# A change to a kernel

A Trainium2 kernel in Tile for eight cores. Each change is traced through the code before it is run; then its result is given, and at the end why.

## The inputs

From the reference program:

~~~python
kernel_name = 'mk_perceiver_d1_seqx_r2_171e0f'
~~~

The reference program's inputs, by name, type and shape, before any split over the cores:

~~~text
x: bfloat16 [16, 64, 512]
ctx_1024: bfloat16 [16, 1601, 512]
L0_xattn_Wq: bfloat16 [512, 512]
L0_xattn_Wk: bfloat16 [512, 512]
L0_xattn_Wv: bfloat16 [512, 512]
L0_xattn_Wp: bfloat16 [512, 512]
L0_xattn_bp: bfloat16 [512]
L0_attn_Wq: bfloat16 [512, 512]
L0_attn_bq: bfloat16 [512]
L0_attn_Wk: bfloat16 [512, 512]
L0_attn_bk: bfloat16 [512]
L0_attn_Wv: bfloat16 [512, 512]
L0_attn_bv: bfloat16 [512]
L0_attn_Wo: bfloat16 [512, 512]
L0_attn_bo: bfloat16 [512]
L0_ffn_W_fc: bfloat16 [2048, 512]
L0_ffn_W_proj: bfloat16 [512, 2048]
~~~

## The kernel

This version passes the check below.

~~~python
from fractions import Fraction
import ml_dtypes
import numpy as np
import concourse.bass as bass
from concourse import mybir
from concourse.kernels.custom_comms.operand import DstId, remote_transfer
from concourse.libnrt import CoreAddress, get_dma_mask_from_physical, logical_to_physical_core_id
from concourse.masks import make_identity
B3 = ("core_a", "core_b", "hbm")
BF = mybir.dt.bfloat16
F32 = mybir.dt.float32
AF = mybir.ActivationFunctionType
OP = mybir.AluOpType
NH, HD, D, NQ, NK, NB = 16, 32, 512, 64, 1601, 2
FF = 2048
EPS = 1e-5
SC = HD ** -0.5
SUM_RANGE = 1e13
def input_shard_spec():
    return {"x": (B3, None, None), "ctx_1024": (B3, None, None)}
def lif_thresholds(beta=Fraction(9, 10), thr=Fraction(1), steps=5):
    pieces = [(None, None, Fraction(0), Fraction(0), 0)]
    for _ in range(steps):
        new = []
        for lo, hi, a, c, n in pieces:
            cuts = [lo]
            if a > 0:
                t = (thr - c) / a
                if (lo is None or t > lo) and (hi is None or t < hi):
                    cuts.append(t)
            cuts.append(hi)
            for l, h in zip(cuts, cuts[1:]):
                fired = (a > 0 and l is not None and a * l + c >= thr) or (a == 0 and c > thr)
                a2, c2 = beta * a + 1, beta * c - (thr if fired else 0)
                t = (thr - c2) / a2
                if (l is None or t > l) and (h is None or t < h):
                    new.append((l, t, a2, c2, n))
                    new.append((t, h, a2, c2, n + 1))
                else:
                    new.append((l, h, a2, c2, n + (l is not None and a2 * l + c2 >= thr)))
        pieces = new
    out = []
    for (_, h, _, _, n), (l, _, _, _, m) in zip(pieces, pieces[1:]):
        assert h == l and m >= n
        out += [float(h)] * (m - n)
    assert len(out) == steps and pieces[0][4] == 0
    return out
def tables():
    bf = ml_dtypes.bfloat16
    bias = -(2.0 ** np.linspace(-4.0, -0.3, NH))[:, None] * np.arange(NQ)[None, :]
    E = np.repeat(np.exp(bias).reshape(2, 2, 4, NQ).transpose(1, 3, 0, 2).reshape(128, 8)[:, :, None], HD, axis=2).astype(bf)
    ind = np.zeros((4, 128), bf)
    ali = np.zeros((4, 4, 2, NQ), bf)
    for half in range(2):
        a = np.stack([np.stack([bias[4 * (2 * gh + half) + r] for gh in range(2)]) for r in range(4)]) / SC
        hi = a.astype(bf)
        ali[half], ali[2 + half] = hi, (a - hi.astype(np.float64)).astype(bf)
        ind[half, half * 64:half * 64 + 64] = ind[2 + half, half * 64:half * 64 + 64] = 1
    sel = np.zeros((128, 2, NQ), bf)
    for r in range(4):
        for gh in range(2):
            sel[32 * r + gh, gh, :] = 1
    return {"E": E, "ind": ind, "ali": ali, "sel": sel}
def kernel(tc, ins, outs):
    nc = tc.nc
    PS = bass.MemoryType.PSUM
    x, ctx = ins["x"], ins["ctx_1024"]
    cf = ctx.rearrange("b s d -> (b s) d")
    xf = x.rearrange("b s d -> (b s) d")
    taus = lif_thresholds()
    consts = tables()
    with (
        tc.tile_pool(name="w", bufs=1) as wp,
        tc.tile_pool(name="work", bufs=1) as wk,
        tc.tile_pool(name="pt", bufs=3) as ptp,
        tc.tile_pool(name="pm", bufs=3, space=PS) as pm,
        tc.tile_pool(name="pa", bufs=1, space=PS) as pa,
    ):
        nc.scalar.preload_act_table_set("natural_log_exp_and_others")
        def wload(name, shape=(128, 4, 512)):
            return wp.tile(list(shape), BF, name=name)
        yT = wload("yT", (128, 4, NB * NK + 14))
        ytail = wload("ytail", (128, 4, 16))
        x_all = wload("x_all", (128, 512))
        x_row = wload("x_row", (128, 2, 512))
        Wk, Wv, Wq, Wp = (wload(n) for n in ("Wk", "Wv", "Wq", "Wp"))
        aq, ak, av, ao = (wload(n) for n in ("aqT", "akT", "avT", "aoT"))
        fc = wload("fcT", (128, 4, FF))
        pj = wload("pjT", (128, 16, 512))
        bor, bvE = wload("bor", (64, 512)), wload("bvE", (128, 8, HD))
        bq, bk = (wload(n, (128, 4)) for n in ("bq", "bk"))
        E, ind, ali, sel = (wload(n, c.shape) for n, c in consts.items())
        def natural(w):
            return w.rearrange("(k p) e -> p k e", p=128)
        def tr(out, in_):
            nc.sync.dma_start_transpose(out=out, in_=in_)
        def ytr(a, b):
            tr(yT[:, :, a:b], cf[a:b, :])
        wk_in = natural(ins["L0_xattn_Wk"])
        nc.scalar.dma_start(out=Wk[:, :, 0:256], in_=wk_in[:, :, 0:256])
        ytr(0, 256)
        nc.scalar.dma_start(out=Wk[:, :, 256:512], in_=wk_in[:, :, 256:512])
        ytr(256, 512)
        nc.scalar.dma_start(out=x_all[:], in_=xf)
        nc.scalar.dma_start(out=Wv[:], in_=natural(ins["L0_xattn_Wv"]))
        ytr(512, 1024)
        nc.scalar.dma_start(out=Wq[:], in_=natural(ins["L0_xattn_Wq"]))
        for a, b in ((1024, 1616), (1616, 2128), (2128, 2640), (2640, 3200)):
            ytr(a, b)
        tr(ytail[:], cf[3186:3202, :])
        nc.gpsimd.tensor_copy(yT[:, :, 3200:3202], ytail[:, :, 14:16])
        nc.sync.dma_start(out=Wp[:], in_=natural(ins["L0_xattn_Wp"]))
        nc.sync.dma_start(out=x_row[0:64], in_=x.rearrange("b s d -> s b d"))
        for b in range(2):
            nc.sync.dma_start(out=x_row[64:128, b, :], in_=ins["L0_xattn_bp"][:].partition_broadcast(64))
        nc.sync.dma_start(out=bor[:], in_=ins["L0_attn_bo"][:].partition_broadcast(64))
        for t, (n, c) in zip((E, ind, ali, sel), consts.items()):
            nc.sync.dma_start(out=t[:], in_=nc.inline_tensor(c, name="tbl_" + n)[:])
        with nc.allow_non_contiguous_dma(reason="small bias columns"):
            for t, n in ((bq, "bq"), (bk, "bk")):
                nc.sync.dma_start(out=t[:], in_=ins["L0_attn_" + n].rearrange("(k p) -> p k", p=128))
        for h in range(2):
            for a in range(2):
                c0 = (2 * a + h) * 128
                nc.sync.dma_start(out=bvE[h * 64:(h + 1) * 64, a * 4:(a + 1) * 4, :],
                                  in_=ins["L0_attn_bv"][c0:c0 + 128].partition_broadcast(64).rearrange("p (r d) -> p r d", r=4))
        nc.gpsimd.tensor_mul(bvE[:], bvE[:], E[:])
        for t, n in ((aq, "Wq"), (ak, "Wk"), (av, "Wv"), (ao, "Wo")):
            tr(t[:], ins["L0_attn_" + n][:, :])
        for i in range(4):
            tr(fc[:, :, i * 512:(i + 1) * 512], ins["L0_ffn_W_fc"][i * 512:(i + 1) * 512, :])
        for i in range(4):
            tr(pj[:, i * 4:(i + 1) * 4, :], ins["L0_ffn_W_proj"][:, i * 512:(i + 1) * 512])
        ident = wload("ident", (128, 128))
        make_identity(nc, ident[:])
        twice = wload("twice", (128, 64))
        for h in range(2):
            nc.gpsimd.tensor_copy(twice[h * 64:(h + 1) * 64, :], ident[h * 64:(h + 1) * 64, h * 64:(h + 1) * 64])
        ones = wload("ones", (128, 32))
        nc.gpsimd.memset(ones[:], 1.0)
        epsc = wp.tile([128, 1], F32, name="epsc")
        nc.gpsimd.memset(epsc[:], EPS)
        negm = wload("negm", (128, 4, 32))
        nc.gpsimd.memset(negm[:], 0.0)
        def mm(shape, dtype=F32, tag="mm"):
            return pm.tile(list(shape), dtype, tag=tag, name=tag)
        turn = [""]
        def wtile(shape, dtype, tag):
            tag = tag + turn[0]
            return wk.tile(list(shape), dtype, tag=tag, name=tag)
        def ln_apply_T(X, mv, n, tag, then=lambda: None):
            rs = wtile([n, 2], F32, "rs")
            nc.scalar.activation(rs[:, 0:1], mv[:, 1:2], AF.Ln, bias=epsc[:n, :])
            nc.scalar.activation(rs[:, 1:2], rs[:, 0:1], AF.Exp, scale=-0.5)
            xn = wtile([n, 512], BF, "xn" + tag)
            shared = turn[0] == "1" and tag == "c"
            if shared:
                nm = wtile([n, 1], F32, "nm")
                nc.vector.tensor_scalar(nm[:], mv[:, 0:1], rs[:, 1:2], -1.0, OP.mult, OP.mult)
                nc.scalar.activation(xn[:, 0:256], X[0], AF.Identity, bias=nm[:], scale=rs[:, 1:2])
            for c in range(int(shared), 2):
                nc.vector.tensor_scalar(xn[:, c * 256:(c + 1) * 256], X[c], mv[:, 0:1], rs[:, 1:2], OP.subtract, OP.mult)
            then()
            yield
            tp = mm([128, 4, n], BF)
            for k in range(4):
                nc.tensor.transpose(tp[:, k, :], xn[:, k * 128:(k + 1) * 128], ident[:n, :n])
            xT = wtile([128, 4, n], BF, "xT" + tag)
            nc.vector.tensor_copy(xT[:], tp[:])
            return xT
        def recip(out, in_, tag):
            l = wtile([128, 256], F32, tag)
            nc.scalar.activation(l[:], in_, AF.Ln)
            nc.scalar.activation(out, l[:], AF.Exp, scale=-1.0)
        KT = wload("KT", (128, 4, NK))
        V = wload("V", (128, 13, 512))
        QT = wload("QT", (128, 4, 128))
        res = [wload("res%d" % b, (128, 256)) for b in range(2)]
        def kproj(b, c):
            k0 = b * NK + c * 512
            k1 = min(k0 + 512, (b + 1) * NK)
            parts = [(k0, k1)] if b or c else [(0, 256), (256, 512)]
            for g2 in ((0, 1), (2, 3)):
                for a, e in parts:
                    for g in g2:
                        p = mm([128, 512])
                        for k in range(4):
                            nc.tensor.matmul(p[:, :e - a], lhsT=Wk[:, k, g * 128:(g + 1) * 128], rhs=yT[:, k, a:e], start=k == 0, stop=k == 3)
                        (nc.scalar.copy if g == 3 else nc.vector.tensor_copy)(KT[:, g, a - b * NK:e - b * NK], p[:, :e - a])
                        yield
        def vproj(b, t):
            k0 = b * NK + t * 128
            n = min(128, (b + 1) * NK - k0)
            p = mm([128, 512])
            for k in range(4):
                nc.tensor.matmul(p[:n, :], lhsT=yT[:, k, k0:k0 + n], rhs=Wv[:, k, :], start=k == 0, stop=k == 3)
            (nc.scalar.copy if t % 2 else nc.vector.tensor_copy)(V[:n, t, :], p[:n, :])
        def scores(b, ts):
            sc = pa.tile([128, 4, 512], F32, tag="sc", name="sc")
            for i, t in enumerate(ts):
                k0 = t * 128
                n = min(128, NK - k0)
                for g in range(4):
                    for r in range(4):
                        nc.tensor.matmul(sc[:n, r, i * 256 + g * 64:i * 256 + g * 64 + 64], lhsT=KT[r * 32:(r + 1) * 32, g, k0:k0 + n],
                                         rhs=QT[r * 32:(r + 1) * 32, g, b * 64:(b + 1) * 64], start=True, stop=True, tile_position=(r * 32, 0))
            n = min(128, NK - ts[0] * 128)
            pt = ptp.tile([128, 4, 512], BF, tag="pt", name="pt")
            w = 256 * len(ts)
            nc.scalar.activation(pt[:n, :, :w], sc[:n, :, :w], AF.Exp, scale=SC)
            if len(ts) == 1:
                return pt, pt
            ps = ptp.tile([128, 4, 256], BF, tag="ps", name="ps")
            nc.vector.tensor_add(ps[:], pt[:, :, 0:256], pt[:, :, 256:512])
            if ts[0] % 4 == 0:
                half.append(ps)
                return pt, None
            return pt, (half.pop(), ps)
        def pv(b, ts, pts, acc):
            pt, ps = pts
            for i, t in enumerate(ts):
                n = min(128, NK - t * 128)
                last = t == 12
                for g in range(4):
                    for r in range(4):
                        h = 4 * g + r
                        nc.tensor.matmul(acc[r * 32:(r + 1) * 32, g * 64:(g + 1) * 64], lhsT=V[:n, t, h * 32:(h + 1) * 32],
                                         rhs=pt[:n, r, i * 256 + g * 64:i * 256 + (g + 1) * 64], start=t == 0 and g == 0, stop=last,
                                         tile_position=(0, r * 32), skip_group_check=True)
            if last:
                owed.append(ps)
            for s in owed:
                m = n if s is ps else 128
                for r in range(4):
                    nc.tensor.matmul(acc[r * 32:(r + 1) * 32, 256:512], lhsT=ones[:m, :], rhs=s[:m, r, 0:256],
                                     start=False, stop=s is ps, tile_position=(0, r * 32), skip_group_check=True)
            owed.clear()
            if ps and t == 11:
                owed.extend(ps)
            elif ps and not last:
                both = ptp.tile([128, 4, 256], BF, tag="ps2", name="ps2")
                nc.vector.tensor_add(both[:], ps[0][:], ps[1][:])
                owed.append(both)
        accs, half, owed, fill, flag_value = {}, [], [], [], []
        bad = wp.tile([128, 1], BF, name="bad")
        nc.gpsimd.memset(bad[:], 0.0)
        flag = wp.tile([1, 1], mybir.dt.int32, name="flag")
        def xattn(b):
            pend = None
            for c in range(7):
                ts = [2 * c, 2 * c + 1] if c < 6 else [12]
                if b == 0 and c < 2:
                    yield from kproj(0, c)
                elif c % 2 == 0 and (b or c > 2):
                    yield from kproj(b, c // 2)
                if b == 0 and c == 0:
                    pro = prologue()
                    for t in range(4):
                        next(pro, None)
                        vproj(b, t)
                elif b or c > 1:
                    for t in ts:
                        vproj(b, t)
                        yield
                pt = scores(b, ts)
                if pend:
                    if b not in accs:
                        accs[b] = pa.tile([128, 512], F32, tag="acc", name="acc")
                    pv(b, *pend, accs[b])
                yield c == 6 or None
                pend = (ts, pt)
            pv(b, *pend, accs[b])
            yield
        def xattn_max(b):
            nm = wtile([64, 4, 32], BF, "nm")
            nc.vector.memset(nm[:], 0.0)
            part = wtile([64, 4], F32, "part")
            for g in range(4):
                for r in range(4):
                    for j in range(4):
                        w = min(512, NK - j * 512)
                        p = mm([64, 512])
                        nc.tensor.matmul(p[:, :w], lhsT=QT[r * 32:(r + 1) * 32, g, b * 64:(b + 1) * 64], rhs=KT[r * 32:(r + 1) * 32, g, j * 512:j * 512 + w],
                                         start=True, stop=True, tile_position=(r * 32, 0))
                        nc.vector.tensor_reduce(part[:, j:j + 1], p[:, :w], mybir.AxisListType.X, OP.max)
                    nc.vector.tensor_reduce(nm[:, r, g:g + 1], part[:], mybir.AxisListType.X, OP.max, negate=True)
            mp = mm([128, 64], BF)
            nc.tensor.transpose(mp[:], nm[:].rearrange("q r c -> q (r c)"), ident[:64, :64])
            mT = wtile([128, 64], BF, "nmT")
            nc.vector.tensor_copy(mT[:], mp[:])
            qb, mb = (wtile([128, 4, 4, 64], BF, n) for n in ("qb", "mb"))
            nc.vector.memset(qb[:], 0.0)
            for r in range(4):
                nc.vector.tensor_copy(qb[r * 32:(r + 1) * 32, :, r, :], QT[r * 32:(r + 1) * 32, :, b * 64:(b + 1) * 64])
            nc.vector.tensor_tensor(mb[:], ident[:].rearrange("p (r c) -> p c r", r=4)[:, 0:4, :].unsqueeze(3).to_broadcast([128, 4, 4, 64]),
                                    mT[:].unsqueeze(1).unsqueeze(1).to_broadcast([128, 4, 4, 64]), OP.mult)
            one = wtile([128, 128], BF, "one")
            nc.vector.memset(one[:], 1.0)
            sums = pa.tile([128, 512], F32, tag="acc", name="acc")
            vals = [mm([128, 2, 256]) for _ in range(2)]
            for c in range(7):
                ts = [2 * c, 2 * c + 1] if c < 6 else [12]
                sc = pa.tile([128, 4, 512], F32, tag="sc", name="sc")
                for i, t in enumerate(ts):
                    n = min(128, NK - t * 128)
                    for g in range(4):
                        out = sc[:n, g, i * 256:(i + 1) * 256]
                        nc.tensor.matmul(out, lhsT=KT[:, g, t * 128:t * 128 + n], rhs=qb[:, g, :, :].rearrange("p r q -> p (r q)"), start=True, stop=False)
                        nc.tensor.matmul(out, lhsT=one[:, :n], rhs=mb[:, g, :, :].rearrange("p r q -> p (r q)"), start=False, stop=True)
                pt = ptp.tile([128, 4, 512], BF, tag="pt", name="pt")
                w = 256 * len(ts)
                nc.scalar.activation(pt[:n, :, :w], sc[:n, :, :w], AF.Exp, scale=SC)
                for i, t in enumerate(ts):
                    for g in range(4):
                        nc.tensor.matmul(vals[g // 2][:, g % 2, :], lhsT=V[:n, t, g * 128:(g + 1) * 128], rhs=pt[:n, g, i * 256:(i + 1) * 256],
                                         start=t == 0 and g % 2 == 0, stop=t == 12, skip_group_check=True)
                    for r in range(4):
                        nc.tensor.matmul(sums[r * 32:(r + 1) * 32, 256:512], lhsT=ones[:n, :], rhs=pt[:n, :, i * 256 + r * 64:i * 256 + (r + 1) * 64],
                                         start=t == 0, stop=t == 12, tile_position=(0, r * 32), skip_group_check=True)
            acc = wtile([128, 512], F32, "accs")
            nc.vector.tensor_copy(acc[:, 256:512], sums[:, 256:512])
            for r in range(4):
                for g in range(4):
                    nc.vector.tensor_copy(acc[r * 32:(r + 1) * 32, g * 64:(g + 1) * 64], vals[g // 2][r * 32:(r + 1) * 32, g % 2, r * 64:(r + 1) * 64])
            accs[b] = acc
        def prologue():
            st = wtile([128, 6], F32, "st")
            nc.vector.bn_stats(st[:], x_all[:])
            mv = wtile([128, 2], F32, "mv")
            nc.vector.bn_aggr(mv[:], st[:])
            xT = yield from ln_apply_T([x_all[:, 0:256], x_all[:, 256:512]], mv, 128, "a")
            yield
            p = mm([128, 4, 128])
            for g in range(4):
                for k in range(4):
                    nc.tensor.matmul(p[:, g, :], lhsT=Wq[:, k, g * 128:(g + 1) * 128], rhs=xT[:, k, :], start=k == 0, stop=k == 3)
            nc.vector.tensor_copy(QT[:], p[:])
            yield
        def two_banks(n, w):
            t = pa.tile([128, 4, 512], F32, tag="sc", name="sc")
            return [t[:n, i, 0:w] for i in range(2)]
        def out_proj(aT, W, add, split, banks=None):
            w = 512 // split
            X = banks or [mm([64, w])[:] for _ in range(split)]
            st = wtile([64, split, 6], F32, "st2")
            for c in range(split):
                nc.tensor.matmul(X[c], lhsT=twice[:], rhs=add[:, c * w:(c + 1) * w], start=True, stop=False)
            yield
            for c in range(split):
                for g in range(4):
                    nc.tensor.matmul(X[c], lhsT=aT[:, g, :], rhs=W[:, g, c * w:(c + 1) * w], start=False, stop=g == 3)
                nc.vector.bn_stats(st[:, c, :], X[c])
            mv = wtile([64, 2], F32, "mv2")
            nc.vector.bn_aggr(mv[:], st[:].rearrange("p a b -> p (a b)"))
            return [X[c * split // 2][:, c * 256 % w:c * 256 % w + 256] for c in range(2)] + X, mv
        def v4(ap):
            return ap.rearrange("p (g q) -> p g q", g=4)
        def tail(b, redo=False):
            acc = accs[b]
            aT = wtile([128, 4, 64], BF, "aT")
            rec = wtile([128, 256], F32, "rec")
            recip(rec[:], acc[:, 256:512], "lns")
            nc.vector.tensor_tensor(aT[:], v4(acc[:, 0:256]), v4(rec[:]), OP.mult)
            if not redo:
                ext = wtile([128, 2], F32, "ext")
                nc.vector.tensor_reduce(ext[:, 0:1], acc[:, 256:512], mybir.AxisListType.X, OP.max)
                nc.vector.tensor_reduce(ext[:, 1:2], acc[:, 256:512], mybir.AxisListType.X, OP.min)
                nc.vector.scalar_tensor_tensor(bad[:], ext[:, 0:1], SUM_RANGE, bad[:], OP.is_gt, OP.add)
                nc.vector.scalar_tensor_tensor(bad[:], ext[:, 1:2], 1.0 / SUM_RANGE, bad[:], OP.is_lt, OP.add)
            x1, mv = yield from out_proj(aT, Wp, x_row[:, b, :], 1, two_banks(64, 512)[:1] if b else None)
            x1s = wtile([64, 512], F32, "x1s")
            xhl = wtile([128, 512], BF, "xhl")
            n1 = yield from ln_apply_T(x1, mv, 64, "b", lambda: (nc.scalar.copy if b else nc.vector.tensor_copy)(x1s[:], x1[2]))
            nc.gpsimd.tensor_add(x1s[:], x1s[:], bor[:])
            nc.gpsimd.tensor_copy(xhl[0:64, :], x1s[:])
            nc.gpsimd.tensor_sub(xhl[64:128, :], x1s[:], xhl[0:64, :])
            yield
            qk = []
            for w, bias, nm in ((aq, bq, "q2"), (ak, bk, "k2")):
                p = mm([128, 4, 64])
                for g in range(4):
                    for k in range(4):
                        nc.tensor.matmul(p[:, g, :], lhsT=w[:, k, g * 128:(g + 1) * 128], rhs=n1[:, k, :], start=k == 0, stop=k == 3)
                t = wtile([128, 4, 64], BF, nm)
                nc.vector.tensor_tensor(t[:], p[:], bias[:].unsqueeze(2).to_broadcast([128, 4, 64]), OP.add)
                qk.append(t)
            yield
            sq = pa.tile([128, 4, 512], F32, tag="sc", name="sc")
            for r in range(4):
                nc.tensor.matmul(sq[:, r, 0:128], lhsT=ind[:], rhs=ali[:, r, :, :], start=True, stop=False, skip_group_check=True)
            for g in range(4):
                for r in range(4):
                    h0 = (g % 2) * 64
                    nc.tensor.matmul(sq[h0:h0 + 64, r, (g // 2) * 64:(g // 2) * 64 + 64], lhsT=qk[0][r * 32:(r + 1) * 32, g, :], rhs=qk[1][r * 32:(r + 1) * 32, g, :],
                                     start=False, stop=True, tile_position=(r * 32, h0), skip_group_check=True)
            nc.vector.tensor_reduce(negm[:, :, 0:2], sq[:, :, 0:128].rearrange("p r (c k) -> p r c k", c=2), mybir.AxisListType.X, OP.max, negate=True)
            p = mm([128, 256])
            for k in range(4):
                for b2 in range(2):
                    nc.tensor.matmul(p[b2 * 64:(b2 + 1) * 64, :], lhsT=n1[:, k, :], rhs=av[:, k, :].rearrange("p (a b e) -> p b a e", a=2, b=2)[:, b2],
                                     start=k == 0, stop=k == 3, tile_position=(0, b2 * 64), skip_group_check=True)
            v2, v2f = wtile([128, 8, HD], BF, "v2"), wtile([128, 8, HD], F32, "v2f")
            nc.vector.tensor_tensor(v2f[:], p[:].rearrange("p (h d) -> p h d", h=8), E[:], OP.mult)
            nc.gpsimd.tensor_add(v2[:], v2f[:], bvE[:])
            yield
            mp = mm([128, 128], BF)
            nc.tensor.transpose(mp[:], negm[:].rearrange("p r c -> p (r c)"), ident[:])
            mT = wtile([128, 128], BF, "mT")
            nc.vector.tensor_copy(mT[:], mp[:])
            if b and not redo:
                nbad = mm([1, 1])
                nc.tensor.matmul(nbad[:], lhsT=bad[:], rhs=ones[:, 0:1], start=True, stop=True)
                nc.vector.tensor_copy(flag[:], nbad[:])
            sc = pa.tile([128, 4, 512], F32, tag="sc", name="sc")
            hs = [(a, b2, r) for a in range(2) for b2 in range(2) for r in range(4)]
            for a, b2, r in hs:
                nc.tensor.matmul(sc[b2 * 64:(b2 + 1) * 64, r, a * 64:(a + 1) * 64], lhsT=qk[1][r * 32:(r + 1) * 32, 2 * a + b2, :], rhs=qk[0][r * 32:(r + 1) * 32, 2 * a + b2, :],
                                 start=a == 0, stop=False, tile_position=(r * 32, b2 * 64), skip_group_check=True)
            yield
            for a, b2, r in hs:
                nc.tensor.matmul(sc[b2 * 64:(b2 + 1) * 64, r, a * 64:(a + 1) * 64], lhsT=sel[r * 32:(r + 1) * 32, a, :], rhs=mT[r * 32:(r + 1) * 32, b2 * 64:(b2 + 1) * 64],
                                 start=False, stop=True, tile_position=(r * 32, b2 * 64), skip_group_check=True)
            p2 = wtile([128, 4, 128], BF, "p2")
            nc.scalar.activation(p2[:], sc[:, :, 0:128], AF.Exp, scale=SC)
            yield
            o = pa.tile([128, 4, 512], F32, tag="sc", name="sc")
            for bank, lhs in ((2, E), (0, v2)):
                for a, b2, r in hs:
                    nc.tensor.matmul(o[r * 32:(r + 1) * 32, bank + b2, a * 64:(a + 1) * 64], lhsT=lhs[b2 * 64:(b2 + 1) * 64, a * 4 + r, :], rhs=p2[b2 * 64:(b2 + 1) * 64, r, a * 64:(a + 1) * 64],
                                     start=True, stop=True, tile_position=(b2 * 64, r * 32), skip_group_check=True)
            oT = wtile([128, 4, 64], BF, "oT")
            rec = wtile([128, 2, 128], F32, "rec2")
            ln2 = wtile([128, 2, 128], F32, "ln2")
            nc.scalar.activation(ln2[:], o[:, 2:4, 0:128], AF.Ln)
            nc.scalar.activation(rec[:], ln2[:], AF.Exp, scale=-1.0)
            nc.vector.tensor_tensor(oT[:].rearrange("p (a b) q -> p b a q", a=2), o[:, 0:2, 0:128].rearrange("p b (a q) -> p b a q", a=2),
                                    rec[:].rearrange("p b (a q) -> p b a q", a=2), OP.mult)
            x2, mv = yield from out_proj(oT, ao, xhl[:], b + 1)
            x5 = wtile([128, 256], F32, "x5")
            for c in range(2):
                nc.scalar.mul(x5[c * 64:(c + 1) * 64, :], x2[c], 5.0)
            n2 = yield from ln_apply_T(x2, mv, 64, "c")
            yield
            hT = wtile([128, 16, 64], BF, "hT")
            ys = []
            def ffn1(f4):
                p = mm([128, 4, 64])
                for f in range(4):
                    ff = f4 * 4 + f
                    for k in range(4):
                        nc.tensor.matmul(p[:, f, :], lhsT=fc[:, k, ff * 128:(ff + 1) * 128], rhs=n2[:, k, :], start=k == 0, stop=k == 3)
                rl = wtile([128, 4, 64], F32, "rl" + "ab"[f4 % 2])
                nc.scalar.activation(rl[:], p[:], AF.Relu)
                nc.vector.tensor_tensor(hT[:, f4 * 4:(f4 + 1) * 4, :], rl[:], p[:], OP.mult)
            w = 128 * (2 - b)
            def ffn2(f4, cs):
                if not ys:
                    ys.extend([two_banks(128, w)[0], pa.tile([128, w], F32, tag="acc", name="acc")[:]] if b else [mm([128, w])[:]])
                for c in cs:
                    for f in range(f4 * 4, f4 * 4 + 4):
                        for hf in range(2):
                            nc.tensor.matmul(ys[c][hf * 64:(hf + 1) * 64, :], lhsT=hT[:, f, :], rhs=pj[:, f, hf * 256 + c * w:hf * 256 + (c + 1) * w],
                                             start=f == 0, stop=f == 15, tile_position=(0, hf * 64), skip_group_check=True)
            def lif(c, ts):
                xs = x5[:, c * w:(c + 1) * w]
                for tau in ts:
                    nc.vector.scalar_tensor_tensor(xs, ys[c], tau, xs, OP.is_gt, OP.add)
            for st in "F0 F1 F2 F3 Y0 Y1a Y2a Y3a Y1b Y2b Y3b".split() if b else "F0 F1 F2 Y0 Y1 Y2 F3 Y3".split():
                f4 = int(st[1])
                if st[0] == "F":
                    ffn1(f4)
                else:
                    ffn2(f4, {"a": (0,), "b": (1,)}.get(st[2:], range(len(ys) or b + 1)))
                if st == "Y3a":
                    lif(0, taus[:3])
                if st not in ("Y3", "Y3b"):
                    yield
            if b == 0:
                lif(0, taus[:2])
                yield
                lif(0, taus[2:4])
                yield
                lif(0, taus[4:])
                nc.scalar.mul(res[b][:], x5[:], 0.2)
            else:
                last = wtile([128, 128], F32, "last")
                lif(1, taus[:1])
                lif(0, taus[3:4])
                lif(1, taus[1:2])
                lif(0, taus[4:])
                nc.scalar.mul(res[b][:, 0:128], x5[:, 0:128], 0.2)
                lif(1, taus[2:3])
                nc.vector.tensor_scalar(last[:], ys[1], taus[4], 0.2, OP.is_gt, OP.mult)
                lif(1, taus[3:4])
                nc.vector.scalar_tensor_tensor(res[b][:, 128:256], x5[:, 128:256], 0.2, last[:], OP.mult, OP.add)
            yield
        warm = wload("warm", (128, 512))
        nc.vector.memset(warm[:], 0.0)
        every = wload("every", (128, 8, 512))
        nc.gpsimd.memset(every[:], 0.0)
        of = outs[0].rearrange("(r b) s (h c) -> h s r b c", b=2, h=2)
        def send(cc, b):
            slot = cc.sems[b]
            cs = slice(b * 256, (b + 1) * 256)
            for arm in tc.SwitchCoreId([mybir.EngineType.Pool], n=128):
                rank = arm.logical % 8
                phys = [logical_to_physical_core_id(arm.logical - rank + r, arm.node_id_4) for r in range(8)]
                if rank == 0:
                    if b == 0:
                        cc.wait_entry_barrier(synchronizes=[every[:, 1:8, :]])
                    n = sum(get_dma_mask_from_physical(p, phys[0]).bit_count() for p in phys[1:])
                    cc.wait_inc(slot, n, acquire=[every[:, 1:8, cs]])
                else:
                    to = CoreAddress.from_physical(phys[0])
                    cc.remote_dma_fused([remote_transfer(
                        dst_ids=[DstId(rid=to.rid, pnc=to.pnc)], dma_engine_mask=get_dma_mask_from_physical(phys[rank], phys[0]),
                        remote_sem=slot.sem, src=res[b][:], dst=every[:, rank, cs])])
        def store_own(b):
            for h in range(2):
                nc.sync.dma_start(out=of[h, :, 0, b, :], in_=res[b][h * 64:(h + 1) * 64, :])
        def store(b):
            for h in range(2):
                nc.sync.dma_start(out=of[h, :, 1:8, b, :], in_=every[h * 64:(h + 1) * 64, 1:8, b * 256:(b + 1) * 256])
        PE = {mybir.EngineType.PE}
        with tc.manual_schedule(engines=PE):
            pw = mm([128, 512])
            for _ in range(8):
                nc.tensor.matmul(pw[:], lhsT=warm[:, 0:128], rhs=warm[:], start=True, stop=True)
            u0, u1 = xattn(0), xattn(1)
            for mark in u0:
                if mark:
                    break
            next(u1)
            next(u0)
            t0, t1 = tail(0), tail(1)
            def step(t, k):
                turn[0] = k
                more = next(t, False) is None
                turn[0] = ""
                return more
            for i, mark in enumerate(u1, 1):
                for _ in range([1, 3, 9, 10, 11, 13, 14, 22, 24, 28].count(i)):
                    step(t0, "0")
                if mark:
                    break
            def play(seq):
                for k in seq:
                    if k in "01":
                        step((t0, t1)[int(k)], k)
                    elif k == "v":
                        flag_value.append(nc.values_load(flag[0:1, 0:1], min_val=0, max_val=512))
                    elif k == "e":
                        next(u1)
                    elif k == "f":
                        fill.append(pa.tile([128, 512], F32, tag="acc", name="acc"))
                        warmup(1)
                    else:
                        warmup(int(k[1:]))
            def warmup(n):
                for i in range(n):
                    nc.tensor.matmul(fill[-1][:, 256:512], lhsT=warm[:, 0:128], rhs=warm[:, 0:256], start=True, stop=True, skip_group_check=True)
        both = PE | {mybir.EngineType.DVE}
        with tc.manual_schedule(engines=both):
            play("0 e 1 0 0 1 f 0 0 0 d3 1 d4 1 0 1 d2 1 1 0 1 0 v d8 1 0 d16".split())
        with tc.collective(replica_groups=[list(range(8))], shared_outs=[every[:, 1:8, :]], sems=2) as cc:
            with tc.If(flag_value[0] < 1) as safe:
                store_own(0)
                send(cc, 0)
                store(0)
                with tc.manual_schedule(engines=both):
                    play(['1', 'f', 'd2', '1', '1', '1', '1'])
                    while step(t1, "1"):
                        pass
                store_own(1)
                send(cc, 1)
                store(1)
            with safe.Else():
                turn[0] = "0"
                for b in (1, 0):
                    if b == 0:
                        for c in range(4):
                            for _ in kproj(0, c):
                                pass
                        for t in range(13):
                            vproj(0, t)
                    xattn_max(b)
                    for _ in tail(b, True):
                        pass
                turn[0] = ""
                for b in range(2):
                    store_own(b)
                    send(cc, b)
                    store(b)
~~~

## The check

Each version is built for the chip and then run in the instruction-level simulator with its race detector on. The run must end, and the outputs must be finite and agree with the reference within bounds. A version can fail by a data race, a semaphore race, a deadlock, NaN or inf, wrong values, a read of memory that it has not written, or a refusal by the build. The simulator fills memory that was never written with NaN and refuses most reads of bytes that still belong to an earlier tile. Tile gives a tile its slot at its first write; tiles of one tag take their slots in the order in which the code first writes them, while other ready work may be reordered; a deadlock over slots is found when the kernel is built.

## Change 1, to the kernel above

~~~diff
--- before.py
+++ after.py
@@ -368,6 +368,7 @@
                 nc.vector.scalar_tensor_tensor(bad[:], ext[:, 0:1], SUM_RANGE, bad[:], OP.is_gt, OP.add)
                 nc.vector.scalar_tensor_tensor(bad[:], ext[:, 1:2], 1.0 / SUM_RANGE, bad[:], OP.is_lt, OP.add)
             x1, mv = yield from out_proj(aT, Wp, x_row[:, b, :], 1, two_banks(64, 512)[:1] if b else None)
+            yield
             x1s = wtile([64, 512], F32, "x1s")
             xhl = wtile([128, 512], BF, "xhl")
             n1 = yield from ln_apply_T(x1, mv, 64, "b", lambda: (nc.scalar.copy if b else nc.vector.tensor_copy)(x1s[:], x1[2]))
@@ -436,6 +437,7 @@
             nc.vector.tensor_tensor(oT[:].rearrange("p (a b) q -> p b a q", a=2), o[:, 0:2, 0:128].rearrange("p b (a q) -> p b a q", a=2),
                                     rec[:].rearrange("p b (a q) -> p b a q", a=2), OP.mult)
             x2, mv = yield from out_proj(oT, ao, xhl[:], b + 1)
+            yield
             x5 = wtile([128, 256], F32, "x5")
             for c in range(2):
                 nc.scalar.mul(x5[c * 64:(c + 1) * 64, :], x2[c], 5.0)
@@ -539,7 +541,7 @@
                 turn[0] = ""
                 return more
             for i, mark in enumerate(u1, 1):
-                for _ in range([1, 3, 9, 10, 11, 13, 14, 22, 24, 28].count(i)):
+                for _ in range([1, 3, 3, 9, 10, 11, 13, 14, 22].count(i)):
                     step(t0, "0")
                 if mark:
                     break
@@ -561,14 +563,16 @@
                     nc.tensor.matmul(fill[-1][:, 256:512], lhsT=warm[:, 0:128], rhs=warm[:, 0:256], start=True, stop=True, skip_group_check=True)
         both = PE | {mybir.EngineType.DVE}
         with tc.manual_schedule(engines=both):
-            play("0 e 1 0 0 1 f 0 0 0 d3 1 d4 1 0 1 d2 1 1 0 1 0 v d8 1 0 d16".split())
+            play("e 1 0 1 0 1 f d9 0 d4 1 0 1 0 1 0 1 1 0 1 0 0 v 1 1 0 0 d6".split())
         with tc.collective(replica_groups=[list(range(8))], shared_outs=[every[:, 1:8, :]], sems=2) as cc:
             with tc.If(flag_value[0] < 1) as safe:
+                with tc.manual_schedule(engines=both):
+                    play("1 0 0 f d2".split())
                 store_own(0)
                 send(cc, 0)
                 store(0)
                 with tc.manual_schedule(engines=both):
-                    play(['1', 'f', 'd2', '1', '1', '1', '1'])
+                    play("1 1 1 1".split())
                     while step(t1, "1"):
                         pass
                 store_own(1)
~~~

### Trace

1. The diff, hunk by hunk.
   - Hunk 1 adds a `yield` in `tail` after the first `out_proj`. It touches X (tag "mm" for b=0, "sc" for b=1) and `mv2`.
   - Hunk 2 adds a `yield` after the second `out_proj`. It touches the "mm" tiles X2.
   - Hunk 3 reduces the step list for t0 from 10 entries to 9.
   - Hunk 4 rewrites the play string and moves "1 0 0 f d2" into the If, before `store_own(0)`. It touches `ys` (mm), `x5`, `res[0]`, the "acc" filler and the flag load.

2. Segments of `tail(0)`, new numbering:
   - 1 aT and X; 2 matmuls and bn_stats; 3 xn; 4 xT; 5 q2/k2; 6 sq and v2; 7 mp and sc; 8 p2; 9 o and X2; 10 matmuls and stats; 11 x5 and xn; 12 xT.
   - 13-15 F0-F2; 16-18 Y0-Y2; 19 F3; 20 Y3 with two thresholds; 21 two more; 22 the last and `res[0]`.

   Zeros: 9 in the u1 loop, 11 in play, 2 in the If, which makes 22. The generator reaches its `res` write before `store_own(0)`.

3. u1 yields 7+3+7+3+7+3+6 = 36 up to the mark. One is taken earlier, so i runs 1..35 and every listed i is reached. Segments fall at 1:1, 2 and 3:3, 4:9, 5:10, 6:11, 7:13, 8:14, 9:22. Old segment 2 covered new 2 and 3 and also ran at i=3, so the early schedule is unchanged.

4. Does "sc" or "acc" block u1?
   - Segment 7 takes sc at i=13 and segment 8 reads it out at i=14. The next `scores` is at i=16.
   - Segment 9's `o` is at i=22, and the next `scores` is at i=26.
   - accs[1] is first written before yield i=9, and accs[0] is last read in segment 1 at i=1.

   Each reader precedes the next tile.

5. X2 of t0 is now held from i=22 through play segment 11, instead of until i=24. Each later kproj or vproj tile is evacuated in its own step, and two mm slots remain. Slots come from a free pool; the old play already held `ys` while more than two other mm tiles went by. No stall follows.

6. Play, traced.
   - `e` finishes pv into acc. t1 seg1 reads acc and takes sc. t0 seg10. t1 seg2. t0 seg11 frees X2. t1 seg3 frees sc.
   - `f` takes acc, whose readers all lie in t1 seg1; then d9.
   - t0 seg12, t1 seg4, F0, t1 seg5 (two mm), F1, t1 seg6, F2, t1 seg7 (mp, nbad), t1 seg8.
   - Y0 takes `ys`, then t1 seg9 takes two mm. All three slots are now held.

7. Does anything ask for a fourth slot before release? Y1 and Y2 write only `ys`, and `v` takes none. t1 seg10 computes the statistics; seg11 reads both X tiles with `x5`, the ACT Identity and the DVE tensor_scalar. Only afterwards does F3 ask for a slot. PE waits there on ACT and DVE work that depends only on earlier PE work, so there is no cycle.

8. Is the flag written before `v`? `nc.vector.tensor_copy(flag[:], nbad[:])` is in t1 seg7, and nine "1" steps precede `v`. Both tails' `bad` updates are in seg1. The value is complete.

9. Inside the If: t1 seg12, t0 seg21 and seg22, a new `f` and d2. After that come `store_own(0)` and `send`, which read `res[b]`; Tile tracks that dependency from the ACT write. Four ones then run F0-F3, and the while loop's first step, Y0, takes sc and acc. The filler's last write is d2, so acc frees.

10. Do the tiles that cross into the If hurt the Else? `ys` and `x5` with tag "x50" are written before it and last used only in the safe branch. The Else redoes `tail` with `turn[0] = "0"` and asks for "x50" again, with bufs=1. At run time the earlier accesses are either before the If or not executed, so the data are sound, and `res[0]` is rewritten in full. Whether a release attached to the safe branch frees the slot for the Else at build time is not shown by these lines. For mm, the Else manages with two slots: `vals` takes two after `p` and `mp` are read.

11. New neighbours: `st2`, `mv2` and `rs` carry the turn suffix, and each is read before its next tile. No new operand, shape or engine appears, and SBUF does not grow.

12. Weighing: the counts, the mm peak of three and the flag order all close. The riskiest new access is `x5`/`ys` used inside the If while the Else reuses "x50". The printed order closes the data side, and a slot deadlock at build stays possible but unshown. The forecast is a pass with that reservation.

Verdict before the run: it passes the check (chance of passing: 62 in 100).

### Result

The version deadlocked.

~~~text
concourse.bass_interp.DeadlockException: Deadlock detected!
Tile x50_3305 (needed by I-3306, InstActivation from kernel.py::443) is waiting for a slot of tag 'x50' (without tag= or offset=, a tile's tag is its name) of pool 'work' (bufs=1); all of that tag's slots are held by x50_1791.
If the tiles on a line above must be live at the same time, raise bufs= for their tag or give some of them another tag.
Core 0, ins I-3312, InstTensorScalarPtr from kernel.py::162 deadlocked waiting for instruction I-3306, InstActivation from kernel.py::443 to complete in instruction I-3312
Core 0, ins I-3313, InstTensorScalarPtr from kernel.py::162 deadlocked waiting for instruction I-3307, InstActivation from kernel.py::443 to complete in instruction I-3313
Core 0, ins I-3315, InstMatmult from kernel.py::167 deadlocked waiting for instruction I-3312, InstTensorScalarPtr from kernel.py::162 to complete in instruction I-3315
Core 0, ins I-3316, InstMatmult from kernel.py::167 deadlocked waiting for instruction I-3312, InstTensorScalarPtr from kernel.py::162 to complete in instruction I-3316
Core 0, ins I-3316, InstMatmult from kernel.py::167 deadlocked waiting for instruction I-3315, InstMatmult from kernel.py::167 to start in instruction I-3316
Core 0, ins I-3317, InstMatmult from kernel.py::167 deadlocked waiting for instruction I-3315, InstMatmult from kernel.py::167 to start in instruction I-3317
Core 0, ins I-3318, InstMatmult from kernel.py::167 dead
~~~

## Trying a fix

Step 10 found it: with `bufs=1`, `x50_1791` is the first `tail(0)`'s `x5`, still used by segments 21 and 22 inside the If. `x50_3305`, for the Else's `I-3306`, never gets that slot. Its last uses, and those of `ys`, must precede the If.

~~~diff
--- before.py
+++ after.py
@@ -564,9 +564,9 @@
         both = PE | {mybir.EngineType.DVE}
         with tc.manual_schedule(engines=both):
-            play("e 1 0 1 0 1 f d9 0 d4 1 0 1 0 1 0 1 1 0 1 0 0 v 1 1 0 0 d6".split())
+            play("e 1 0 1 0 1 f d9 0 d4 1 0 1 0 1 0 1 1 0 1 0 0 v 1 1 0 0 0 0 d6".split())
         with tc.collective(replica_groups=[list(range(8))], shared_outs=[every[:, 1:8, :]], sems=2) as cc:
             with tc.If(flag_value[0] < 1) as safe:
                 with tc.manual_schedule(engines=both):
-                    play("1 0 0 f d2".split())
+                    play("1 f d2".split())
                 store_own(0)
                 send(cc, 0)
~~~

Thirteen zeros in the play plus nine in the u1 loop still make 22, so `x50` and `ys` have their last use before either arm. The two moved segments take no mm, sc or acc tile. The tiles of `t1` that cross into the If carry suffix 1, which the Else never asks for. A fault that the deadlock hid remains possible, but the slot order otherwise stays as traced, so a pass is likely. Chance of passing: 90 in 100.

The patched version passed the check.

The run confirms that nothing else in this version fails the check; the patched version was not run on a chip. The patch cures the fault for the check. It gives up the placing of segments 21 and 22 behind the If's first "1", while the rest of the change stays. The message names only `x50`. That the last uses of `ys` must precede the If as well is not shown, since both moved together and no run separates them. A second slot for `x5` is another place to mend, untried.

## Why change 1 failed

A tile is released only after all its accessors, and an If is scheduled as one unit, so for a tile first written before the If, a release that waits for an accessor in the safe arm cannot serve a request in the Else. The slot wait is the message's; the tie to the arm is read from the code. In the passing kernel `tail(0)` had 20 segments, ten plus ten, all before the If.

On a chip. The build stops while the instructions are being ordered, so no program exists and nothing reaches a chip.

The trace in hindsight. Step 10 went wrong. It asked the right question, noted that "x50" has bufs=1 and is last used in the safe branch, and then left open "Whether a release attached to the safe branch frees the slot for the Else at build time". It settled the data side and left the slot side unsettled.

The printed code had the rest: `tail` under `turn[0] = "0"` in the Else requests `wtile([128, 256], F32, "x5")`, and steps 2 and 9 had already put segments 21 and 22 in the If. Step 12 then weighed this as a reservation and forecast a pass.

The counts of 22 segments, 36 yields and nine "1" steps before `v` hold on recount. The two free "mm" slots in step 10 were not tested by a run, because the patched version ends the use of `ys` before the If.

To carry over. When steps of a generator move into a `tc.If` arm, list the tiles first written before it and last accessed inside it, and check that the other arm never asks for a new tile of the same tag when that tag has no spare slot.
